# A change to a kernel

A Trainium2 kernel in raw Bass. Each change is traced through the code before it is run; then its result is given, and at the end why.

## The inputs

The reference program's inputs, by name, type and shape:

~~~text
x: float32 [2, 1024, 256]
ctx_768: float32 [2, 154, 192]
mask_BxS2_bf1: bool [2, 154]
g_xattn: float32 [4]
g_ffn: float32 [4]
L0_xattn_Wq: float32 [256, 256]
L0_xattn_Wk: float32 [192, 256]
L0_xattn_Wv: float32 [192, 256]
L0_xattn_Wo: float32 [256, 256]
L0_ffn_cn_w1: float32 [256, 256]
L0_ffn_cn_b1: float32 [256]
L0_ffn_cn_w2: float32 [256, 128]
L0_ffn_cn_b2: float32 [128]
L0_ffn_cn_w3: float32 [128, 64]
L0_ffn_cn_b3: float32 [64]
L0_ffn_cn_w4: float32 [64, 1]
L0_ffn_cn_b4: float32 [1]
L0_ffn_gc_w1: float32 [256, 128]
L0_ffn_gc_b1: float32 [128]
L0_ffn_gc_w2: float32 [128, 64]
L0_ffn_gc_b2: float32 [64]
L0_ffn_gc_w3: float32 [64, 1]
L0_ffn_gc_b3: float32 [1]
L0_ffn_adaptive_range: float32 [1]
L1_xattn_Wq: float32 [256, 512]
L1_xattn_Wk: float32 [192, 512]
L1_xattn_Wv: float32 [192, 512]
L1_xattn_Wout: float32 [512, 256]
L1_xattn_bout: float32 [256]
L1_ffn_w1: float32 [1024, 256]
L1_ffn_b1: float32 [1024]
L1_ffn_w2: float32 [256, 1024]
L1_ffn_b2: float32 [256]
L2_xattn_wq: float32 [256, 256]
L2_xattn_bq: float32 [256]
L2_xattn_wk: float32 [192, 256]
L2_xattn_bk: float32 [256]
L2_xattn_wv: float32 [192, 256]
L2_xattn_bv: float32 [256]
L2_xattn_wo: float32 [256, 256]
L2_xattn_bo: float32 [256]
L2_ffn_Wr: float32 [256, 8]
L2_ffn_br: float32 [8]
L2_ffn_W1: float32 [8, 256, 512]
L2_ffn_b1: float32 [8, 512]
L2_ffn_W2: float32 [8, 512, 256]
L2_ffn_b2: float32 [8, 256]
L3_xattn_Wq: float32 [256, 256]
L3_xattn_bq: float32 [256]
L3_xattn_Wk: float32 [192, 256]
L3_xattn_bk: float32 [256]
L3_xattn_Wv: float32 [192, 256]
L3_xattn_bv: float32 [256]
L3_xattn_Wo: float32 [256, 256]
L3_xattn_bo: float32 [256]
L3_xattn_ln_gamma: float32 [256]
L3_xattn_ln_beta: float32 [256]
L3_ffn_router_w: float32 [256, 16]
L3_ffn_router_b: float32 [16]
L3_ffn_w_gate: float32 [16, 256, 352]
L3_ffn_w_up: float32 [16, 256, 352]
L3_ffn_w_down: float32 [16, 352, 256]
L3_ffn_sw_gate: float32 [256, 352]
L3_ffn_sw_up: float32 [256, 352]
L3_ffn_sw_down: float32 [352, 256]
~~~

## The kernel

This version passes the check below. Parts that the changes do not touch are left out, as marked.

~~~python
import concourse.bass as bass
from concourse import mybir
from contextlib import ExitStack
F32 = mybir.dt.float32
BF16 = mybir.dt.bfloat16
U32 = mybir.dt.uint32
U8 = mybir.dt.uint8
ALU = mybir.AluOpType
ACT = mybir.ActivationFunctionType
AX = mybir.AxisListType
RMAX = bass.bass_isa.ReduceOp.max
P = 128
B, S, D = 2, 1024, 256
T = B * S
NT = T // P
CH = 512
NC = T // CH
TPC = CH // P
CPB = NC // B
DK = D // P
M, CD = 154, 192
MR = M - P
BIG = float(2.0 ** 100)
ROUND = 12582912.0
PHASES = 8
HEADS = {0: (16, 16), 1: (8, 64), 2: (16, 16), 3: (16, 16)}
E2, H2 = 8, 512
E3, F3 = 16, 352
CAP = 320
F3T = [128, 128, 96]
# ... lines 31 to 34 left out
        self.banks, self.filled, self.read, self.order, self.emptied = banks, filled, read, {}, 0
    def take(self, pe, *key):
        i = len(self.order)
        assert key not in self.order, key
        self.order[key] = i
        if i >= len(self.banks):
            pe.wait_ge(self.read, i - len(self.banks) + 1)
        return self.banks[i % len(self.banks)]
    def n(self, *key):
        return self.order[key] + 1
    def get(self, eng, *key):
        assert self.order[key] == self.emptied, (key, self.order[key], self.emptied)
        self.emptied += 1
        eng.wait_ge(self.filled, self.order[key] + 1)
        return self.banks[self.order[key] % len(self.banks)]
class Steps:
    def __init__(self, eng, sem):
        self.eng, self.sem, self.count = eng, sem, 0
    def did(self, ins):
        self.count += 1
        ins.then_inc(self.sem, 1)
        return self.count
    def wait(self, count=None):
        self.eng.wait_ge(self.sem, self.count if count is None else count)
# ... lines 59 to 63 left out
    def take(self, shape, dt=F32):
        n = 1
        for s in shape:
            n *= s
        words = n if dt in (F32, U32) else (n + 1) // 2 if dt == BF16 else (n + 3) // 4
        ap = self.t[:, self.at:self.at + words]
        self.at += (words + 7) // 8 * 8
        assert self.at <= self.words, (self.at, self.words)
        if dt != F32:
            ap = ap.bitcast(dt)[:, 0:n]
        if len(shape) > 1:
            names = "abcd"[:len(shape)]
            ap = ap.rearrange("p (" + " ".join(names) + ") -> p " + " ".join(names),
                              **{k: s for k, s in zip(names, shape)})
        return ap
def bc(ap, shape):
    return ap.broadcast_to(shape)
def build(nc, A, out):
    ctx = ExitStack()
    with ctx:
        def sb(name, shape, dt=F32):
            return ctx.enter_context(nc.sbuf_tensor(name, shape, dt))
# ... lines 86 to 88 left out
        RA = Ring(banks[0:2], sem("a_bank_filled"), sem("a_bank_read"))
        RB = Ring(banks[2:4], sem("b_bank_filled"), sem("b_bank_read"))
        RC = Ring(banks[4:8], sem("c_bank_filled"), sem("c_bank_read"))
        X = sb("X", [P, NT, D])
        ident = sb("ident", [P, P])
        identb = sb("identb", [P, P], BF16)
        ones = sb("ones", [P, P])
        zeros = sb("zeros", [P, D])
        before = sb("before", [P, P], BF16)
        onesb = sb("onesb", [P, P], BF16)
        hmask = {16: sb("hmask16", [P, 8]), 64: sb("hmask64", [P, 2])}
        sel = sb("sel", [65, 16, P], BF16)
        selr = sb("selr", [65, 4, 4, 32], BF16)
        sgn = sb("sgn", [P, 1])
        nhalf = sb("nhalf", [P, NT])
        iota = sb("iota", [P, 16])
        gates = sb("gates", [P, 8])
        tg = sb("tg", [P, 8])
        ctxT = sb("ctxT", [P, 2, B * M])
# ... lines 108 to 116 stand in the diff
        consts = sem("constants_made")
        tg_made = sem("gates_made")
        ctxT_made = sem("context_transposed")
        ln_stats = sem("ln_statistics")
        ln_rstd = sem("ln_rstd_made")
        ln_y = sem("ln_normalised")
# ... lines 123 to 159 left out
        zero_made = sem("zeros_made")
# ... lines 161 to 172 left out
        ph = []
        loads = []
# ... lines 175 to 178 left out
        def kin(ap):
            return ap.rearrange("(k p) n -> p k n", p=P)
        def ctxw(w, dst):
            return [(dst[:, 0, :], w[0:P, :]), (dst[0:CD - P, 1, :], w[P:CD, :])]
        for L in range(4):
            H, hd = HEADS[L]
            HD = H * hd
            MT, hpm, G = HD // P, P // hd, H // 4
# ... lines 187 to 190 left out
            pre = f"L{L}_xattn_"
            nm = dict(Wq="wq", Wk="wk", Wv="wv", Wo="wo") if L == 2 else dict(Wq="Wq", Wk="Wk", Wv="Wv", Wo="Wo")
            if L == 1:
                nm["Wo"] = "Wout"
            ld = []
# ... lines 196 to 202 stand in the diff
            if L == 2:
                v["bq"], v["bk"], v["bv"], v["bo"] = w.take((DK,)), w.take((DK,)), w.take((HD,)), w.take((D,))
                ld += [(v["bq"], col(A[pre + "bq"], DK)), (v["bk"], col(A[pre + "bk"], DK)),
                       (v["bv"], row(A[pre + "bv"], HD)), (v["bo"], row(A[pre + "bo"], D))]
            if L == 1:
                v["bo"] = w.take((D,))
                ld.append((v["bo"], row(A[pre + "bout"], D)))
            if L == 3:
# ... lines 211 to 236 stand in the diff
                ctxN = scratch.take((2 * B, CD))
                v["sel"] = scratch.take((B * H, P), BF16)
                v["selr"] = scratch.take((B * 4, 4, 32), BF16)
# ... lines 240 to 252 left out
            pre = f"L{L}_ffn_"
            v = dict()
            ld = []
# ... lines 256 to 350 left out
        def lnorm(p, c):
            return NC * p + c + 1
# ... lines 353 to 366 left out
        def _(pe):
# ... lines 368 to 374 left out
            def attention(p, L):
                v = ph[p]
                H, hd, MT, hpm, G, HD = (v[k] for k in ("H", "hd", "MT", "hpm", "G", "HD"))
                pe.wait_ge(w_loaded[p], 16 * len(loads[p]))
                if L == 0:
                    pe.wait_ge(consts, NCONST)
                    pe.wait_ge(in_loaded, 16 * NIN)
                    for b in range(B):
# ... lines 383 to 386 left out
                        pe.transpose(bk[0:CD - P, 160 + P:160 + M], ctxN[0:MR, B + b, P:CD],
                                     ident[0:MR, 0:MR]).then_inc(RA.filled, 1)
# ... lines 389 to 414 left out
                for what, c in ATT:
                    b = c // CPB
                    cs = slice(c * CH, (c + 1) * CH)
                    if what == "front":
                        transpose_y(p, v, c)
                        pe.wait_ge(RA.read, RA.n(p, "yT", c, DK - 1))
                        if L == 3:
# ... lines 422 to 430 stand in the diff
                            for m in range(MT):
                                bk = RA.take(pe, p, "q", c, m)
                                for i in range(TPC):
                                    last = pe.transpose(bk[:, i * P:(i + 1) * P],
                                                        v["Y"][:, TPC * c + i, m * P:(m + 1) * P], ident[:])
                                last.then_inc(RA.filled, 1)
                            continue
# ... lines 438 to 444 stand in the diff
                        pe.wait_ge(kz_made, sum(B * ph[2 * l]["MT"] for l in range(L + 1)))
                        if L == 0:
                            pe.wait_ge(mb_made, 1)
                        for i in range(TPC):
                            q0 = c * CH + i * P
# ... lines 450 to 461 left out
                    elif what == "back":
                        pe.wait_ge(kr_made, sum(B * ph[2 * l]["MT"] for l in range(L + 1)))
                        if L == 3:
                            pe.wait_ge(RA.read, RA.n(p, "q", c, MT - 1))
                            pe.wait_ge(kz_made, sum(B * ph[2 * l]["MT"] for l in range(L + 1)))
                        pe.wait_ge(v_made, 4 * (L + 1))
                        if L < 3:
                            pe.wait_ge(RB.read, RB.n(p, "mxs", c, TPC - 1, MT - 1, (hpm - 1) // 3 * 3))
                            bk = RB.take(pe, p, "mx", c)
                            for i in range(TPC):
                                last = pe.transpose(bk[0:H, i * P:(i + 1) * P], v["mx"][:, TPC * c + i, :], ident[:])
# ... lines 473 to 479 stand in the diff
                                    h = 4 * g + j
                                    bk = RC.take(pe, p, "s", c, g, j)
                                    last = pe.matmul(bk[:], v["Kz"][:, (h // hpm) * B + b, h % hpm, 0:P], v["QT"][:, h // hpm, cs],
                                                     start=True, stop=L == 3)
# ... lines 484 to 497 stand in the diff
                                    o = (m - mts[0]) * n
                                    h0 = (4 * g) % hpm
                                    last = pe.matmul(bk[o:o + n, :],
                                                     v["Kr"][:, m * B + b, h0:h0 + n // 32, :].rearrange("p h k -> p (h k)"),
                                                     v["QT"][:, m, cs], start=L == 3, stop=True)
                                last.then_inc(RC.filled, 1)
                            if g > 0:
# ... lines 505 to 544 stand in the diff
                pe.wait_ge(w_loaded[p], 16 * len(loads[p]))
                for c in range(NC):
# ... lines 547 to 559 left out
                for r in range(3):
                    for c in range(NC):
                        cs = slice(c * CH, (c + 1) * CH)
# ... lines 563 to 570 left out
                    for c in range(NC):
                        cs = slice(c * CH, (c + 1) * CH)
# ... lines 573 to 577 left out
                    for c in range(NC):
                        cs = slice(c * CH, (c + 1) * CH)
                        pe.wait_ge(RC.read, RC.n(p, r, "l2", c))
                        bk = RC.take(pe, p, r, "l3", c)
                        pe.matmul(bk[0:64, :], v["w3"][:], v["h2"][:, cs], start=True, stop=True).then_inc(RC.filled, 1)
                    for c in range(NC):
# ... lines 584 to 590 stand in the diff
                        bk = RB.take(pe, p, "fin", c, q)
                        for i in range(2):
                            t = (2 * c + q) * 2 + i
                            for k in range(DK):
                                last = pe.transpose(bk[:, i * D + k * P:i * D + (k + 1) * P], st[1][:, k, t * P:(t + 1) * P], ident[:])
                        last.then_inc(RB.filled, 1)
            def quantised(p):
# ... lines 598 to 625 left out
                for c in range(NC):
                    cs = slice(c * CH, (c + 1) * CH)
# ... lines 628 to 657 left out
            def dense_experts(p):
# ... lines 659 to 676 left out
                for what, e, c in expert_order(E):
                    s = e % 3
                    hs = (e * NC + c) % 3
                    cs = slice(c * CH, (c + 1) * CH)
# ... lines 681 to 691 left out
                    for q in range(2):
                        bk = RB.take(pe, p, "dn", e, c, q)
                        for i in range(2):
                            tt = q * 2 + i
# ... lines 696 to 699 left out
            def routed_experts(p):
# ... lines 701 to 719 left out
                for what, e, c in expert_order(1):
# ... lines 721 to 724 left out
                    for q in range(2):
                        bk = RB.take(pe, p, "dn", E3, c, q)
                        for i in range(2):
                            tt = q * 2 + i
# ... lines 729 to 773 left out
        def _(act):
            st = Steps(act, act_st)
            act.wait_ge(in_loaded, 16 * NIN)
            act.activation(tg[:], gates[:], ACT.Tanh).then_inc(tg_made, 1)
# ... lines 778 to 784 stand in the diff
                if L == 0:
                    for b in range(B):
                        bk = RA.get(act, p, "ctx", b)
                        act.activation(ctxT[:, 0, b * M:(b + 1) * M], bk[:, 0:M], ACT.Copy)
                        act.activation(ctxT[0:CD - P, 1, b * M:(b + 1) * M], bk[0:CD - P, 160:160 + M], ACT.Copy)\
                           .then_inc(RA.read, 1)
                if L == 2:
                    act.wait_ge(w_loaded[p], 16 * len(loads[p]))
                if L == 3:
# ... lines 794 to 802 left out
                    act.sem_inc(kss_made, 1)
                for what, c in ATT:
                    cs = slice(c * CH, (c + 1) * CH)
                    if what == "front":
                        yT(p, v, c)
                        if L == 3:
# ... lines 809 to 815 left out
                            act.sem_inc(qss_made, 1)
# ... lines 817 to 823 left out
                    elif what == "back":
                        for g in range(G):
                            n = c * G + g
                            if n >= v["NPT"]:
                                pc, pg = divmod(n - v["NPT"], G)
                                act.wait_ge(RB.filled, RB.n(p, "av", pc, pg) if hd == 16 else RB.n(p, "av", pc, pg, TPC - 1))
                            for j in range(5):
# ... lines 831 to 837 stand in the diff
            def coupling(p):
                v = ph[p]
                act.wait_ge(w_loaded[p], 16 * len(loads[p]))
                for c in range(NC):
                    yT(p, v, c)
# ... lines 843 to 848 left out
                for r in range(3):
# ... lines 850 to 854 left out
                    for c in range(NC):
                        bk = RC.get(act, p, r, "l2", c)
                        act.activation(v["h2"][:, c * CH:(c + 1) * CH], bk[:], ACT.Gelu, bias=v["b2"][:]).then_inc(RC.read, 1)
# ... lines 858 to 864 left out
            def quantised(p):
                v = ph[p]
                for d in range(DK):
                    bk = RA.get(act, p, "w1T", d)
                    act.activation(v["w1T"][:, d, :], bk[:].bitcast(BF16), ACT.Copy).then_inc(RA.read, 1)
                for d in range(DK):
                    bk = RA.get(act, p, "w2T", d)
                    act.activation(v["w2T"][:, :, d * P:(d + 1) * P],
                                   bk[:].bitcast(BF16).rearrange("p (f j) -> p f j", j=P), ACT.Copy).then_inc(RA.read, 1)
                for c in range(NC):
                    bk = RA.get(act, p, "xT", c)
                    act.activation(v["xT"][:, :, c * CH:(c + 1) * CH],
                                   bk[:].bitcast(BF16).rearrange("p (d j) -> p d j", d=DK), ACT.Copy).then_inc(RA.read, 1)
# ... lines 878 to 899 left out
            def routed_experts(p):
# ... lines 901 to 915 left out
                def tokens_of(e):
                    for d in range(DK):
                        bk = RA.get(act, p, "xeT", e, d)
                        act.activation(v["xeT"][:, e % 2 * DK + d, :], bk[:, 0:CAP], ACT.Copy).then_inc(RA.read, 1)
                tokens_of(0)
                for e in range(E3):
# ... lines 922 to 932 left out
                    act.activation(v["ye"][0:n, e % 3, 2, :], bk[0:n, 0:D], ACT.Copy).then_inc(RC.read, 1)
# ... lines 934 to 948 left out
        def _(pool):
            st = Steps(pool, pool_st)
            for a in (ident, identb, sel, selr):
                st.did(pool.memset(a[:], 0.0))
# ... lines 953 to 959 stand in the diff
                st.did(pool.affine_select(out=a[:], in_=a[:], compare_op=ALU.not_equal, fill=1.0, base=0,
                                          pattern=[[-1, P]], channel_multiplier=1))
# ... lines 962 to 982 left out
            pool.sem_inc(consts, NCONST)
            def norm(p, v):
                for c in range(NC):
                    ts = slice(TPC * c, TPC * (c + 1))
                    pool.wait_ge(ln_stats, lnorm(p, c))
                    st.did(pool.tensor_scalar(rstd[:, ts], mv[:, ts, 1], 1e-5, None, ALU.add))
# ... lines 989 to 998 stand in the diff
                for c in range(NC):
                    a = X[:, TPC * c:TPC * (c + 1), :]
                    last = pool.tensor_tensor(a, a, bc(row.unsqueeze(1), (P, TPC, D)), ALU.add)
                last.then_inc(xbias, 1)
            def attention(p, L):
                v = ph[p]
                H, hd, MT, hpm, G = (v[k] for k in ("H", "hd", "MT", "hpm", "G"))
                st.did(pool.memset(v["V"][:], 1.0))
                st.did(pool.memset(v["Vr"][:], 0.0))
                st.did(pool.memset(v["Kr"][:], 0.0))
                if L == 3:
# ... lines 1010 to 1022 stand in the diff
                    pool.sem_inc(kn_clear, 1)
                norm(p, v)
                if L == 3:
# ... lines 1026 to 1036 left out
                    pool.sem_inc(kn_made, 1)
                base = sum(B * ph[2 * l]["MT"] for l in range(L))
                def last_keys():
                    for n in range(MT * B):
                        pool.wait_ge(kz_made, base + n + 1)
                        pool.tensor_copy(v["Kr"][:, n, :, 0:MR], v["Kz"][:, n, :, P:M]).then_inc(kr_made, 1)
                def queries(c):
# ... lines 1044 to 1050 left out
                        last = pool.tensor_scalar(v["Y"][:, t, :], v["Qp"][:, t, :], v["rs"][:, t:t + 1], None, ALU.mult)
# ... lines 1052 to 1054 left out
                    pool.tensor_tensor(a, a, bc(v["bo"][:].unsqueeze(1), (P, TPC, D)), ALU.add).then_inc(qbo_made, 1)
# ... lines 1056 to 1080 left out
            for p in range(NPH):
# ... lines 1082 to 1094 left out
                if L == 3:
# ... lines 1096 to 1099 left out
                    pool.wait_ge(ln_y, lnorm(p, NC - 1))
                    for t in range(NT):
                        for k in range(2):
                            i = 2 * t + k
                            pool.indirect_dma_start(x_slots, bass.IndirectOffsetOnAxis(ap=v["sidx"][:, i:i + 1], axis=0),
                                                    v["Y"][:, t, :], None).then_inc(scattered, 16)
# ... lines 1106 to 1108 left out
                    for t in range(NT):
                        for k in range(2):
                            i = 2 * t + k
                            dst = (v["Y"] if k == 0 else v["yk"])[:, t, :]
# ... lines 1113 to 1116 left out
        def _(dve):
            st = Steps(dve, dve_st)
# ... lines 1119 to 1132 stand in the diff
            def over(p):
                dve.wait_ge(RB.read, RB.emptied)
                dve.sem_inc(phase_over, 1)
            def attention(p, L):
                v = ph[p]
                H, hd, MT, hpm, G, HD = (v[k] for k in ("H", "hd", "MT", "hpm", "G", "HD"))
                dve.wait_ge(w_loaded[p], 16 * len(loads[p]))
# ... lines 1140 to 1143 left out
                if L in (1, 2):
                    dve.tensor_scalar(v["gbo"][:], v["bo"][:], tg[:, L:L + 1], None, ALU.mult).then_inc(gbo_made, 1)
# ... lines 1146 to 1152 stand in the diff
                        bk = RB.get(dve, p, "k", m)
                        if L == 2:
                            ins = dve.tensor_scalar(v["KTs"][:, m, :], bk[:, 0:B * M], v["bk"][:, m:m + 1], None, ALU.add)
                        elif L == 0:
# ... lines 1157 to 1160 left out
                        dve.wait_ge(RB.read, RB.emptied)
                        for b in range(B):
                            dve.tensor_tensor(v["Kz"][:, m * B + b, :, :],
                                              bc(v["KTs"][:, m, b * M:(b + 1) * M].unsqueeze(1), (P, hpm, M)),
                                              bc(hmask[hd][:].unsqueeze(2), (P, hpm, M)), ALU.mult).then_inc(kz_made, 1)
                def values():
                    for b in range(B):
# ... lines 1168 to 1176 left out
                        dve.sem_inc(RB.read, 1)
                        dve.sem_inc(v_made, 1)
# ... lines 1179 to 1189 left out
                        dve.sem_inc(RB.read, 1)
                        dve.sem_inc(v_made, 1)
                if L < 3:
                    keys()
                    if L == 0:
                        for b in range(B):
                            st.did(dve.tensor_copy(v["sel"][0:65, b * H:(b + 1) * H, :], sel[:]))
                            st.did(dve.tensor_copy(v["selr"][0:65, b * 4:(b + 1) * 4, :, :], selr[:]))
# ... lines 1198 to 1200 left out
                            st.did(dve.tensor_copy(v["sel"][64:65, b * H:(b + 1) * H, :],
                                                   bc(v["mb"][64:65, b, 0:P].unsqueeze(1), (1, H, P))))
                            st.did(dve.tensor_copy(v["selr"][64:65, b * 4:(b + 1) * 4, :, 0:MR]
                                                   .rearrange("p g j k -> p (g j) k"),
                                                   bc(v["mb"][64:65, b, P:M].unsqueeze(1), (1, 16, MR))))
                        st.wait()
                        dve.sem_inc(sel0_made, 1)
# ... lines 1208 to 1216 left out
                for what, c in ATT:
                    if what == "front":
                        if L == 3:
                            for q in range(2):
                                bk = RB.get(dve, p, "qp", c, q)
                                t = (2 * c + q) * 2
                                dve.tensor_tensor(v["Qp"][:, t:t + 2, :], bk[:].rearrange("p (t d) -> p t d", t=2),
                                                  bc(v["bq"][:].unsqueeze(1), (P, 2, D)), ALU.add).then_inc(RB.read, 1)
# ... lines 1225 to 1234 left out
                    elif what == "back":
                        if L < 3:
                            bk = RB.get(dve, p, "mx", c)
                            st.did(dve.tensor_scalar(v["negm"][0:H, c, :], bk[0:H, :], -1.0, None, ALU.mult))
                            st.wait()
# ... lines 1240 to 1255 stand in the diff
                            dve.wait_ge(xbias, XB[p])
                        if L < 3:
# ... lines 1258 to 1266 left out
                        dve.wait_ge(RB.read, RB.emptied)
# ... lines 1268 to 1280 left out
                if L == 3:
                    st.wait()
# ... lines 1283 to 1290 stand in the diff
                st.did(dve.tensor_scalar(v["hb"][:, 1:2], v["gb3"][:], 0.5, None, ALU.mult))
                for c in range(NC):
                    for d in range(DK):
                        dve.wait_ge(RA.read, RA.n(p, "yT", c, d))
# ... lines 1295 to 1308 left out
                for r in range(3):
                    old, new = s2[r % 2], s2[(r + 1) % 2]
                    for c in range(NC):
                        cs = slice(c * CH, (c + 1) * CH)
# ... lines 1313 to 1323 left out
                        dve.tensor_tensor(new[:, 1, cs], old[:, 1, cs], w, ALU.subtract).then_inc(state_made, 1)
# ... lines 1325 to 1327 left out
                        bk = RB.get(dve, p, "fin", c, q)
                        add_out(p, bk, 2 * c + q, tg[:, 4:5], False).then_inc(RB.read, 1)
# ... lines 1330 to 1336 stand in the diff
                    st.wait()
                    st.did(dve.tensor_scalar(v[sw][:], v[sw][:], 1e-8, 1.0 / 127.0, ALU.max, ALU.mult))
                    st.wait()
                    st.did(dve.reciprocal(v[iw][:], v[sw][:]))
# ... lines 1341 to 1348 left out
                dve.sem_inc(wq_made, 1)
# ... lines 1350 to 1352 left out
                dve.sem_inc(diag_made, 1)
                bk = RB.get(dve, p, "sw2r")
                dve.tensor_copy(v["sw2r"][:], bk[:, 0:D]).then_inc(RB.read, 1)
                def scale(n):
                    st.wait()
                    dve.sem_inc(xmax_made, 1)
# ... lines 1359 to 1363 left out
                for c in range(NC):
                    dve.wait_ge(ln_y, lnorm(p, c))
# ... lines 1366 to 1369 left out
                for c in range(NC):
# ... lines 1371 to 1375 left out
                    dve.tensor_scalar(v["xi"][:, TPC * c:TPC * (c + 1), :], a, ROUND, None, ALU.subtract).then_inc(xi_made, 1)
# ... lines 1377 to 1393 left out
                for c in range(NC):
# ... lines 1395 to 1399 left out
                    if c == 0:
# ... lines 1401 to 1414 left out
                        dve.sem_inc(rows_made, 1)
                dve.wait_ge(xbias, XB[p])
                for c in range(NC):
                    for q in range(2):
                        bk = RB.get(dve, p, "dn", c, q)
                        o = v["dn"][:, q, :, :]
                        dve.tensor_tensor(o, bk[:].rearrange("p (t d) -> p t d", t=2),
                                          bc(v["rowT"][:].unsqueeze(1), (P, 2, D)), ALU.mult).then_inc(RB.read, 1)
                        dve.wait_ge(RB.read, RB.emptied)
# ... lines 1424 to 1427 left out
            def experts(p, L):
                v = ph[p]
# ... lines 1430 to 1436 stand in the diff
                    dve.tensor_tensor(v["lg"][:, TPC * c:TPC * (c + 1), :],
                                      bk[:, 0:TPC * E].rearrange("p (t e) -> p t e", e=E),
                                      bc(v["br"][:].unsqueeze(1), (P, TPC, E)), ALU.add).then_inc(RB.read, 1)
                dve.wait_ge(RB.read, RB.emptied)
                if L == 3:
# ... lines 1442 to 1445 left out
                    dve.sem_inc(ex_ready, 1)
                    dve.wait_ge(ex_made, 2)
                    st.did(dve.tensor_reduce(r[:, 0, :], v["pre"][:], AX.X, ALU.add))
# ... lines 1449 to 1464 left out
                if L == 2:
                    st.did(dve.tensor_tensor(r[:, 0, :], v["top"][:, :, 1], v["top"][:, :, 0], ALU.subtract))
                    st.wait()
                    dve.sem_inc(ex_ready, 1)
# ... lines 1469 to 1500 left out
                st.did(dve.tensor_tensor(v["G"][:], v["oh"][:], v["oh2"][:], ALU.add))
                st.wait()
                st.did(dve.tensor_scalar(v["G"][:], v["G"][:], gate, None, ALU.mult))
# ... lines 1504 to 1524 left out
            def routed(p, v, gate, g0, g1):
                bk = RB.get(dve, p, "pos")
                st.did(dve.tensor_copy(v["pre"][:], bk[:, 0:NT * E3].rearrange("p (t e) -> p t e", e=E3)))
# ... lines 1528 to 1530 left out
                    st.did(dve.tensor_tensor(v[oh][:], v[oh][:], v["pre"][:], ALU.mult))
# ... lines 1532 to 1537 left out
                st.did(dve.tensor_scalar(v["slot"][:], v["pk"][:], float(CAP), None, ALU.is_lt))
# ... lines 1539 to 1554 left out
                st.did(dve.scalar_tensor_tensor(X[:], v["Y"][:], gate, X[:], ALU.mult, ALU.add))
# ... lines 1556 to 1575 left out
                dve.wait_ge(RB.read, RB.emptied)
                for t in range(NT):
                    if t % 2 == 0:
                        dve.wait_ge(gathered[t // 2], 16 * 4)
                    for k in range(2):
                        src = (v["Y"] if k == 0 else v["yk"])[:, t, :]
                        st.did(dve.scalar_tensor_tensor(X[:, t, :], src, v["wk"][:, t, k:k + 1], X[:, t, :], ALU.mult, ALU.add))
                        st.wait()
                    if t % TPC == TPC - 1:
                        dve.sem_inc(x_out, 1)
# ... lines 1586 to 1597 left out
        @block.sync
        def _(sp):
# ... lines 1600 to 1606 stand in the diff
            for b in range(B):
                sp.dma_start(ctxN[:, b, :], A["ctx_768"][b, 0:P, :]).then_inc(in_loaded, 16)
                sp.dma_start(ctxN[0:MR, B + b, :], A["ctx_768"][b, P:M, :]).then_inc(in_loaded, 16)
            sp.dma_start(gates[:, 0:4], row(A["g_xattn"], 4)).then_inc(in_loaded, 16)
            sp.dma_start(gates[:, 4:8], row(A["g_ffn"], 4)).then_inc(in_loaded, 16)
            load(0)
            if NPH == 8:
                sp.wait_ge(zero_made, 1)
                sp.dma_start(x_slots[0:E3 * CAP, :].rearrange("(p n) d -> p n d", p=P),
                             bc(zeros[:].unsqueeze(1), (P, E3 * CAP // P, D))).then_inc(slots_clear, 16)
            for p in range(1, NPH):
# ... lines 1618 to 1622 left out
                sp.wait_ge(phase_over, p)
                pre = f"L{L}_ffn_"
                if L == 2:
                    for e in range(E2):
                        s = e % 3
                        if e >= 3:
                            sp.wait_ge(RB.filled, RB.n(p, "dn", e - 3, NC - 1, 1))
                        sp.dma_start(v["W1"][:, s], kin(A[pre + "W1"][e])).then_inc(ew_loaded[L][s], 16)
# ... lines 1631 to 1633 left out
                def expert_weights(i):
                    s, e = i % 3, i - 1
                    if i == 3:
                        sp.wait_ge(RB.filled, RB.n(p, "dn", E3, NC - 1, 1))
                    elif i > 3:
                        sp.wait_ge(RC.filled, RC.n(p, "dn", e - 3, 1))
                    g, u, d = (A[pre + n][e] if i else A[pre + "s" + n] for n in ("w_gate", "w_up", "w_down"))
                    for dst, src in ((v["Wg"][:, s], kin(g)), (v["Wu"][:, s], kin(u)),
                                     (v["Wd"][:, s, 0:2], d[0:2 * P, :].rearrange("(m p) n -> p m n", p=P)),
                                     (v["Wd"][0:F3 - 2 * P, s, 2], d[2 * P:F3, :])):
                        sp.dma_start(dst, src).then_inc(ew_loaded[L][s], 16)
                def expert_tokens(e):
                    if e >= 3:
                        sp.wait_ge(RA.filled, RA.n(p, "xeT", e - 3, DK - 1))
# ... lines 1648 to 1689 left out
~~~

## The check

Each version is built for the chip and then run in the instruction-level simulator with its race detector on. The run must end, and the outputs must be finite and agree with the reference within bounds. A version can fail by a data race, a semaphore race, a deadlock, NaN or inf, wrong values, a read of memory that it has not written, or a refusal by the build. The simulator fills memory that was never written with NaN and refuses most reads of bytes that still belong to an earlier tile.

## Change 1, to the kernel above

~~~diff
--- before.py
+++ after.py
@@ -108,9 +108,10 @@
         stats = sb("stats", [P, NT, 6])
         mv = sb("mv", [P, NT, 2])
         rstd = sb("rstd", [P, NT])
+        WoP = sb("WoP", [P, 4, D])
         WA = 4864
         warena = [Arena(sb(f"weights{i}", [P, WA]), WA) for i in range(2)]
-        SA = 35900
+        SA = 35500
         scratch = Arena(sb("scratch", [P, SA]), SA)
         w_loaded = [sem(f"weights_loaded_{p}") for p in range(8)]
         in_loaded = sem("inputs_loaded")
@@ -196,7 +197,8 @@
             v["Wq"] = w.take((DK, HD))
             v["Wk"] = w.take((2, HD))
             v["Wv"] = w.take((2, HD))
-            v["Wo"] = w.take((MT, D))
+            v["vw"] = 32 if hd == 16 else hd + 1
+            v["Wo"] = WoP if hd == 16 else w.take((MT, D))
             ld += ctxw(A[pre + nm["Wk"]], v["Wk"])
             ld += ctxw(A[pre + nm["Wv"]], v["Wv"])
             ld.append((v["Wq"], kin(A[pre + nm["Wq"]])))
@@ -211,26 +213,32 @@
                 for k, s in (("bq", "bq"), ("bk", "bk"), ("bv", "bv"), ("bo", "bo"), ("lg", "ln_gamma"), ("lb", "ln_beta")):
                     v[k] = w.take((D,))
                     ld.append((v[k], row(A[pre + s], D)))
-            ld.append((v["Wo"], kin(A[pre + nm["Wo"]]) if MT == 2 else
-                       A[pre + nm["Wo"]].rearrange("(k p) n -> p k n", p=P)))
             if L == 0:
                 v["m8"] = w.take((B * M,), U8)
                 ld.append((v["m8"], bc(A["mask_BxS2_bf1"].rearrange("(o b) k -> o (b k)", o=1), (P, B * M))))
                 v["m01"] = w.take((B * M,))
                 v["mb"] = w.take((B, M), BF16)
+            if hd == 16:
+                wo = A[pre + nm["Wo"]].rearrange("(g j d) n -> j d g n", j=4, d=hd)
+                ld += [(WoP[32 * j:32 * j + hd, :, :], wo[j]) for j in range(4)]
+            else:
+                ld.append((v["Wo"], A[pre + nm["Wo"]].rearrange("(k p) n -> p k n", p=P)))
             v["Y"] = scratch.take((NT, D))
-            v["yT"] = scratch.take((DK, T))
+            v["yT"] = scratch.take((DK, CH))
             v["QT"] = scratch.take((MT, T))
             v["Kz"] = scratch.take((MT * B, hpm, M))
             v["Kr"] = scratch.take((MT * B, hpm, 32))
-            v["V"] = scratch.take((B, H, hd + 1))
-            v["Vr"] = scratch.take((B, G, 4, hd + 1))
+            v["V"] = scratch.take((B, H, v["vw"]))
+            v["Vr"] = scratch.take((B, G, 4, v["vw"]))
             v["KTs"] = scratch.take((MT, B * M))
             v["NPT"] = 2 if L in (1, 3) else 3
             v["PT"] = scratch.take((v["NPT"], 5, CH))
-            v["O"] = scratch.take((2, TPC, HD)) if L != 3 else scratch.take((1, TPC, HD))
-            v["NO"] = 2 if L != 3 else 1
-            v["rden"] = scratch.take((2, 16))
+            if hd == 16:
+                v["OT"] = scratch.take((G, CH))
+                v["rden"] = scratch.take((2, CH))
+            else:
+                v["O"] = scratch.take((2, TPC, HD))
+                v["rden"] = scratch.take((2, 16))
             v["mx"] = scratch.take((NT, H))
             v["negm"] = scratch.take((NC, CH), BF16)
             if L == 0:
@@ -422,9 +430,9 @@
                             for q in range(2):
                                 bk = RB.take(pe, p, "qp", c, q)
                                 for i in range(2):
-                                    t = (2 * c + q) * 2 + i
+                                    tt = 2 * q + i
                                     for k in range(DK):
-                                        last = pe.matmul(bk[:, i * D:(i + 1) * D], v["yT"][:, k, t * P:(t + 1) * P],
+                                        last = pe.matmul(bk[:, i * D:(i + 1) * D], v["yT"][:, k, tt * P:(tt + 1) * P],
                                                          v["Wq"][:, k, :], start=k == 0, stop=k == DK - 1)
                                 last.then_inc(RB.filled, 1)
                             pe.wait_ge(qn_made, c + 1)
@@ -438,7 +446,7 @@
                         for m in range(MT):
                             bk = RA.take(pe, p, "q", c, m)
                             for k in range(DK):
-                                last = pe.matmul(bk[:], v["Wq"][:, k, m * P:(m + 1) * P], v["yT"][:, k, cs],
+                                last = pe.matmul(bk[:], v["Wq"][:, k, m * P:(m + 1) * P], v["yT"][:, k, :],
                                                  start=k == 0, stop=k == DK - 1)
                             last.then_inc(RA.filled, 1)
                         pe.wait_ge(RA.read, RA.n(p, "q", c, MT - 1))
@@ -473,7 +481,6 @@
                             last.then_inc(RB.filled, 1)
                         if L == 0:
                             pe.wait_ge(sel0_made, 1)
-                        KM = 65 if L == 0 else 64
                         for g in range(G + 1):
                             if g < G:
                                 for j in range(4):
@@ -484,14 +491,14 @@
                                     if L < 3:
                                         if g == 0 and j == 0:
                                             pe.wait_ge(RB.read, RB.n(p, "mx", c))
-                                        s = v["sel"][0:KM, b * H + h, :] if L == 0 else sel[0:KM, h, :]
-                                        last = pe.matmul(bk[:], s, v["negm"][0:KM, c, :], start=False, stop=True)
+                                        s = v["sel"][0:65, b * H + h, :] if L == 0 else sel[0:65, h, :]
+                                        last = pe.matmul(bk[:], s, v["negm"][0:65, c, :], start=False, stop=True)
                                     last.then_inc(RC.filled, 1)
                                 bk = RC.take(pe, p, "s", c, g, 4)
                                 mts = sorted({(4 * g + j) // hpm for j in range(4)})
                                 if L < 3:
-                                    s = v["selr"][0:KM, b * 4 + g, :, :] if L == 0 else selr[0:KM, g, :, :]
-                                    pe.matmul(bk[:], s.rearrange("p j k -> p (j k)"), v["negm"][0:KM, c, :],
+                                    s = v["selr"][0:65, b * 4 + g, :, :] if L == 0 else selr[0:65, g, :, :]
+                                    pe.matmul(bk[:], s.rearrange("p j k -> p (j k)"), v["negm"][0:65, c, :],
                                               start=True, stop=False)
                                 for m in mts:
                                     n = P // len(mts)
@@ -505,40 +512,46 @@
                                 gg = g - 1
                                 slot = (c * G + gg) % v["NPT"]
                                 pe.wait_ge(RC.read, RC.n(p, "s", c, gg, 4))
+                                if hd == 16:
+                                    bk = RB.take(pe, p, "av", c, gg)
+                                    for j in range(4):
+                                        pe.matmul(bk[32 * j:32 * (j + 1), :], v["V"][:, b, 4 * gg + j, :],
+                                                  v["PT"][:, slot, j, :], start=True, stop=False)
+                                    for j in range(4):
+                                        last = pe.matmul(bk[32 * j:32 * (j + 1), :], v["Vr"][:, b, gg, j, :],
+                                                         v["PT"][:, slot, 4, :], start=False, stop=True)
+                                    last.then_inc(RB.filled, 1)
+                                    continue
                                 w = hd + 1
                                 for i in range(TPC):
-                                    if hd == 16:
-                                        bk = RB.take(pe, p, "av", c, gg) if i == 0 else bk
-                                        o = i * 4 * w
-                                    else:
-                                        bk = RB.take(pe, p, "av", c, gg, i)
-                                        o = 0
+                                    bk = RB.take(pe, p, "av", c, gg, i)
                                     qs = slice(i * P, (i + 1) * P)
-                                    pe.matmul(bk[:, o:o + 4 * w], v["PT"][:, slot, 4, qs],
+                                    pe.matmul(bk[:, 0:4 * w], v["PT"][:, slot, 4, qs],
                                               v["Vr"][:, b, gg, :, :].rearrange("p j d -> p (j d)"), start=True, stop=False)
                                     for j in range(4):
-                                        last = pe.matmul(bk[:, o + j * w:o + (j + 1) * w], v["PT"][:, slot, j, qs],
+                                        last = pe.matmul(bk[:, j * w:(j + 1) * w], v["PT"][:, slot, j, qs],
                                                          v["V"][:, b, 4 * gg + j, :], start=False, stop=j == 3)
-                                    if hd != 16 or i == TPC - 1:
-                                        last.then_inc(RB.filled, 1)
+                                    last.then_inc(RB.filled, 1)
                     else:
                         if hd == 16:
                             pe.wait_ge(RB.read, RB.n(p, "av", c, G - 1))
+                            outs = [v["OT"][:, g, :] for g in range(G)]
                         else:
                             pe.wait_ge(RB.read, RB.n(p, "av", c, G - 1, TPC - 1))
-                        for m in range(MT):
-                            bk = RA.take(pe, p, "oT", c, m)
-                            for i in range(TPC):
-                                last = pe.transpose(bk[:, i * P:(i + 1) * P], v["O"][:, c % v["NO"], i, m * P:(m + 1) * P], ident[:])
-                            last.then_inc(RA.filled, 1)
-                        pe.wait_ge(RA.read, RA.n(p, "oT", c, MT - 1))
+                            for m in range(MT):
+                                bk = RA.take(pe, p, "oT", c, m)
+                                for i in range(TPC):
+                                    last = pe.transpose(bk[:, i * P:(i + 1) * P], v["O"][:, c % 2, i, m * P:(m + 1) * P], ident[:])
+                                last.then_inc(RA.filled, 1)
+                            pe.wait_ge(RA.read, RA.n(p, "oT", c, MT - 1))
+                            outs = [v["QT"][:, m, cs] for m in range(MT)]
                         for q in range(2):
                             bk = RB.take(pe, p, "out", c, q)
                             for i in range(2):
-                                t = (2 * c + q) * 2 + i
-                                for m in range(MT):
-                                    last = pe.matmul(bk[:, i * D:(i + 1) * D], v["QT"][:, m, t * P:(t + 1) * P],
-                                                     v["Wo"][:, m, :], start=m == 0, stop=m == MT - 1)
+                                tt = 2 * q + i
+                                for m, o in enumerate(outs):
+                                    last = pe.matmul(bk[:, i * D:(i + 1) * D], o[:, tt * P:(tt + 1) * P],
+                                                     v["Wo"][:, m, :], start=m == 0, stop=m == len(outs) - 1)
                             last.then_inc(RB.filled, 1)
             def coupling(p):
                 v = ph[p]
@@ -584,7 +597,7 @@
                         cs = slice(c * CH, (c + 1) * CH)
                         pe.wait_ge(RC.read, RC.n(p, r, "l3", c))
                         bk = RC.take(pe, p, r, "l4", c)
-                        pe.matmul(bk[:], v["w4r"][0:64], v["h3"][0:64, cs], start=True, stop=True).then_inc(RC.filled, 1)
+                        pe.matmul(bk[:], v["w4r"][:], v["h3"][:, cs], start=True, stop=True).then_inc(RC.filled, 1)
                 for c in range(NC):
                     pe.wait_ge(state_made, NC * 2 + c + 1)
                     for q in range(2):
@@ -778,7 +791,8 @@
             def yT(p, v, c):
                 for d in range(DK):
                     bk = RA.get(act, p, "yT", c, d)
-                    act.activation(v["yT"][:, d, c * CH:(c + 1) * CH], bk[:], ACT.Copy).then_inc(RA.read, 1)
+                    o = v["yT"][:, d, :] if p % 2 == 0 else v["yT"][:, d, c * CH:(c + 1) * CH]
+                    act.activation(o, bk[:], ACT.Copy).then_inc(RA.read, 1)
             def attention(p, L):
                 v = ph[p]
                 H, hd, MT, hpm, G, HD = (v[k] for k in ("H", "hd", "MT", "hpm", "G", "HD"))
@@ -831,7 +845,7 @@
                                 bk = RC.get(act, p, "s", c, g, j)
                                 act.activation(v["PT"][:, n % v["NPT"], j, :], bk[:], ACT.Exp, scale=float(hd) ** -0.5)\
                                    .then_inc(RC.read, 1)
-                    else:
+                    elif hd == 64:
                         for m in range(MT):
                             bk = RA.get(act, p, "oT", c, m)
                             act.activation(v["QT"][:, m, cs], bk[:], ACT.Copy).then_inc(RA.read, 1)
@@ -953,7 +967,8 @@
             for a in (hmask[16], hmask[64], before, ones, sgn):
                 st.did(pool.memset(a[:], 1.0))
             st.did(pool.memset(nhalf[:], -0.5))
-            pool.memset(zeros[:], 0.0).then_inc(zero_made, 1)
+            pool.memset(zeros[:], 0.0)
+            pool.memset(WoP[:], 0.0).then_inc(zero_made, 1)
             st.did(pool.memset(onesb[:], 1.0))
             st.wait()
             for a in (ident, identb):
@@ -989,10 +1004,7 @@
                     st.wait()
                     st.did(pool.tensor_tensor(rstd[:, ts], rstd[:, ts], nhalf[:, ts], ALU.pow))
                     st.wait()
-                    for t in range(TPC * c, TPC * (c + 1)):
-                        last = pool.tensor_scalar(v["Y"][:, t, :], X[:, t, :], mv[:, t, 0:1], rstd[:, t:t + 1],
-                                                  ALU.subtract, ALU.mult)
-                    last.then_inc(ln_y, 1)
+                    pool.sem_inc(ln_rstd, 1)
             def add_row(row, made, n, p):
                 pool.wait_ge(ln_y, lnorm(p, NC - 1))
                 pool.wait_ge(made, n)
@@ -1010,13 +1022,13 @@
                     st.did(pool.memset(v["ss"][:], 1.0))
                     st.did(pool.memset(v["Kp"][:], 0.0))
                 else:
-                    st.did(pool.memset(v["negm"][0:64], 0.0))
+                    st.did(pool.memset(v["negm"][0:65], 0.0))
                     if L == 0:
                         st.wait()
                         st.did(pool.memset(v["negm"][64:65], 1.0))
                 for j in range(4):
                     st.wait()
-                    st.did(pool.memset(v["Vr"][32 * j:32 * j + MR, :, :, j, hd:hd + 1], 1.0))
+                    st.did(pool.memset(v["Vr"][32 * j:32 * j + MR, :, :, j, hd:v["vw"]], 1.0))
                 st.wait()
                 pool.sem_inc(kv_clear, 1)
                 if L == 3:
@@ -1119,14 +1131,21 @@
             dve.wait_ge(in_loaded, 16 * NIN)
             dve.wait_ge(tg_made, 1)
             dve.wait_ge(consts, NCONST)
-            def x_stats(p):
-                for c in range(NC):
-                    for t in range(TPC * c, TPC * (c + 1)):
-                        st.did(dve.bn_stats(stats[:, t, :], X[:, t, :]))
-                    st.wait()
-                    for t in range(TPC * c, TPC * (c + 1)):
-                        last = dve.bn_aggr(mv[:, t, :], stats[:, t, :])
-                    last.then_inc(ln_stats, 1)
+            def x_norm(p):
+                for c in range(NC + 1):
+                    if c < NC:
+                        for t in range(TPC * c, TPC * (c + 1)):
+                            st.did(dve.bn_stats(stats[:, t, :], X[:, t, :]))
+                        st.wait()
+                        for t in range(TPC * c, TPC * (c + 1)):
+                            last = dve.bn_aggr(mv[:, t, :], stats[:, t, :])
+                        last.then_inc(ln_stats, 1)
+                    if c:
+                        dve.wait_ge(ln_rstd, lnorm(p, c - 1))
+                        for t in range(TPC * (c - 1), TPC * c):
+                            last = dve.tensor_scalar(ph[p]["Y"][:, t, :], X[:, t, :], mv[:, t, 0:1], rstd[:, t:t + 1],
+                                                     ALU.subtract, ALU.mult)
+                        last.then_inc(ln_y, 1)
             def add_out(p, bk, q, scalar, end):
                 a = X[:, 2 * q:2 * q + 2, :]
                 return dve.scalar_tensor_tensor(a, bk[:].rearrange("p (t d) -> p t d", t=2), scalar, a, ALU.mult, ALU.add)
@@ -1146,7 +1165,7 @@
                 if L == 3:
                     st.did(dve.tensor_scalar(v["lg"][:], v["lg"][:], tg[:, L:L + 1], None, ALU.mult))
                     dve.tensor_scalar(v["gb"][:], v["lb"][:], tg[:, L:L + 1], None, ALU.mult).then_inc(gbo_made, 1)
-                x_stats(p)
+                x_norm(p)
                 dve.wait_ge(kv_clear, L + 1)
                 def keys():
                     for m in range(MT):
@@ -1240,16 +1259,23 @@
                             dve.scalar_tensor_tensor(v["negm"][32:32 + H, c, :], bk[0:H, :], -1.0, v["negm"][0:H, c, :],
                                                      ALU.mult, ALU.subtract).then_inc(RB.read, 1)
                         for g in range(G):
-                            for i in range(1 if hd == 16 else TPC):
-                                nq = TPC if hd == 16 else 1
-                                bk = RB.get(dve, p, "av", c, g) if hd == 16 else RB.get(dve, p, "av", c, g, i)
-                                a = bk[:, 0:nq * 4 * (hd + 1)].rearrange("p (q j d) -> p q j d", j=4, d=hd + 1)
-                                r = v["rden"][:, RB.emptied % 2, 0:nq * 4].rearrange("p (q j) -> p q j", j=4)
-                                st.did(dve.reciprocal(r, a[:, :, :, hd]))
+                            if hd == 16:
+                                bk = RB.get(dve, p, "av", c, g)
+                                r = v["rden"][:, g % 2, :]
+                                st.did(dve.stream_shuffle(r, bk[:], [16 + i % 16 for i in range(32)]))
                                 st.wait()
-                                o = v["O"][:, c % v["NO"], i:i + nq, g * 4 * hd:(g + 1) * 4 * hd]\
-                                    .rearrange("p q (j d) -> p q j d", j=4)
-                                dve.tensor_tensor(o, a[:, :, :, 0:hd], bc(r.unsqueeze(3), (P, nq, 4, hd)), ALU.mult)\
+                                st.did(dve.reciprocal(r, r))
+                                st.wait()
+                                dve.tensor_tensor(v["OT"][:, g, :], bk[:], r, ALU.mult).then_inc(RB.read, 1)
+                                continue
+                            for i in range(TPC):
+                                bk = RB.get(dve, p, "av", c, g, i)
+                                a = bk[:, 0:4 * (hd + 1)].rearrange("p (j d) -> p j d", j=4)
+                                r = v["rden"][:, i % 2, 0:4]
+                                st.did(dve.reciprocal(r, a[:, :, hd]))
+                                st.wait()
+                                o = v["O"][:, c % 2, i, g * 4 * hd:(g + 1) * 4 * hd].rearrange("p (j d) -> p j d", j=4)
+                                dve.tensor_tensor(o, a[:, :, 0:hd], bc(r.unsqueeze(2), (P, 4, hd)), ALU.mult)\
                                    .then_inc(RB.read, 1)
                     else:
                         if L in (1, 2):
@@ -1283,8 +1309,10 @@
                 over(p)
             def coupling(p):
                 v = ph[p]
-                x_stats(p)
+                x_norm(p)
                 dve.wait_ge(w_loaded[p], 16 * len(loads[p]))
+                st.did(dve.memset(v["w4r"][64:P], 0.0))
+                st.did(dve.memset(v["h3"][64:P], 0.0))
                 st.did(dve.tensor_copy(v["w4r"][0:64], bc(v["w4"][0:64], (64, P))))
                 st.did(dve.tensor_copy(v["g3r"][0:64], bc(v["g3"][0:64], (64, P))))
                 st.did(dve.tensor_scalar(v["hb"][:, 0:1], v["b4"][:], 0.5, None, ALU.mult))
@@ -1330,7 +1358,7 @@
                 over(p)
             def quantised(p):
                 v = ph[p]
-                x_stats(p)
+                x_norm(p)
                 dve.wait_ge(w_loaded[p], 16 * len(loads[p]))
                 for w, n, sw, iw, wi in (("w1", FT1, "sw1", "iw1", "wi1"), ("w2", DK, "sw2", "iw2", "wi2")):
                     st.did(dve.tensor_reduce(v[sw][:], v[w][:], AX.X, ALU.max, apply_absolute_value=True))
@@ -1430,7 +1458,7 @@
                 E = E2 if L == 2 else E3
                 r = v["r"]
                 gate = tg[:, 4 + L:5 + L]
-                x_stats(p)
+                x_norm(p)
                 dve.wait_ge(w_loaded[p], 16 * len(loads[p]))
                 for c in range(NC):
                     bk = RB.get(dve, p, "lg", c)
@@ -1600,7 +1628,9 @@
             def load(p):
                 if p >= 2:
                     sp.wait_ge(phase_over, p - 1)
-                for dst, src in loads[p]:
+                for i, (dst, src) in enumerate(loads[p]):
+                    if p == 0 and i == len(loads[p]) - 4:
+                        sp.wait_ge(zero_made, 1)
                     sp.dma_start(dst, src, allow_slow_non_contiguous=True).then_inc(w_loaded[p], 16)
             x_v = A["x"].rearrange("b (t p) d -> p (b t) d", p=P)
             sp.dma_start(X[:], x_v).then_inc(in_loaded, 16)
~~~

### Trace

1. Hunks in order.
- Buffers: `WoP` [128,4,256] F32 added; `SA` 35900 to 35500.
- Layout: `vw` is 32 for hd 16 and 65 for hd 64; `Wo` becomes `WoP` for L0, L2 and L3, with four strided loads; `yT` shrinks to one 512-token chunk; `V` and `Vr` widen; `OT` and a wide `rden` replace `O` for hd 16.
- PE: `yT` is indexed inside the chunk; selector matmuls always use 65 rows; `av` for hd 16 makes transposed 32-row outputs; `oT` is dropped for hd 16; `l4` uses 128 rows.
- ACT: `yT` target changes; `oT` evacuation only for hd 64.
- Pool: `WoP` memset carries `zero_made`; the normalise moves away and `ln_rstd` is incremented; `negm` clear covers 65 rows; ones fill `hd:vw`.
- DVE: `x_norm`, shuffle plus reciprocal, and `w4r`/`h3` clears.
- SP: a `zero_made` wait inside `load(0)`.

2. Does SBUF still hold everything? Words per partition from printed allocations: X 4096, ident 128, identb 64, ones 128, zeros 256, before 64, onesb 64, hmasks 10, sel 1024, selr 256, sgn/nhalf/iota/gates/tg 49, ctxT 616, stats/mv/rstd 144, WoP 1024, weights 9728, scratch 35500. The sum is 53151 words, or 212604 bytes, against about 212,800 (the Trainium skill's SBUF page gives about 208 KiB usable). The margin is about 200 bytes. Rounding each tensor to 32 bytes adds 68, so it still fits. Allocations in lines left out cannot be counted.

3. Does the scratch arena fit? L0, as far as printed: Y 4096, yT 1024, QT 4096, Kz 4928, Kr 1024, V 1024, Vr 1024, KTs 616, PT 7680, OT 2048, rden 1024, mx 256, negm 1024, ctxN 768, sel 2048, selr 512: 33192, below 35500, apart from `mb`-like items held in the weight arena. L1: about 30000. L3: the printed common part is 27304; its own extras are left out, and its net change is -3072+1024+992+480+480 = -96. The full L3 and FFN totals cannot be formed.

4. Can chunk c+1 overwrite `yT` while PE still reads chunk c? PE issues `transpose_y(p, v, c)` and then the q (or qp) matmuls. The transposes of c+1 come after those matmuls. ACT writes only after `RA.get(act, p, "yT", c, d)` waits on `RA.filled`, posted by the c+1 transposes. The Trainium skill's TensorE page says matmuls start and complete in program order, so the reads are over. For L3 the reads are the qp matmuls with `tt = 2*q+i`, 0 to 3, inside 512 columns.

5. Are the new `av` groups legal in one bank? For j = 0..3, the output is `bk[32*j:32*(j+1), :]`, with K=128, M=32 and N=512, one full bank. Each start=True clears only its own quadrant, by the PSUM page, so four open groups coexist. Then `Vr[:, b, gg, j, :]` adds with start=False. `Vr` is nonzero only on rows 32j to 32j+25, so it selects head j's tail keys in `PT[..., 4, :]`. All share the full row tile, and column tiles hold disjoint partitions.

6. Which rows hold the denominator? `V` is set to 1.0 and columns 16..31 are meant to stay ones; `Vr` gets ones in `hd:v["vw"]` on the proper rows. The writes of `values()` are left out; they serve 0:hd as the old width hd+1 required. Rows 32j+16..32j+31 therefore hold the same sum. The mask `[16 + i % 16 ...]` puts it on all 32 rows of each quadrant. The reciprocal waits on `st`, and so does the multiply, so the same-engine read-after-write is covered. The multiply has one PSUM input and one SBUF input, which is legal. Rows 16..31 of `OT` come out as 1, finite.

7. Who zeroes the matching rows of `WoP`? Pool does, then `zero_made`; SP waits at `i == len(loads[0]) - 4`, and the four `WoP` loads are the last entries printed in `ld`. Row 32j+d, column g receives source row 64g+16j+d, which is head 4g+j: the same place as `OT[32j+d, g]`. PE waits for all of `w_loaded[p]`, so memset and loads are ordered before its read. The `zeros` memset has no increment now; each Pool core finishes its share before the next instruction's, and the `WoP` memset completes only when all cores do, so `zero_made` covers both.

8. Is `WoP` reloaded too early? Its phases are 0, 4 and 6. `load(4)` waits for `phase_over` 3 and `load(6)` for 5, meaning phases 0..4 are over. Closed by `sp.wait_ge(phase_over, p - 1)`.

9. `OT` has a single copy; can back c+1 write it while out c reads? The old L3 used one `O` copy under the same `ATT`, so out c must precede back c+1 in that list. PE then fills `av(c+1, 0)` after the out matmuls of c, and DVE writes only after that fill. In the other direction, PE waits `RB.read` at `av(c, G-1)`, incremented by the multiply that writes `OT`. For hd 16 both PE and ACT drop `oT`, so ring `RA` keeps matching order. `PT` reuse still waits on `RB.n(p, "av", pc, pg)`, posted by the last `Vr` matmul.

10. Can `x_norm` deadlock? DVE now waits for `ln_rstd`. At c=0 it posts stats 0; at c=1 it posts stats 1 and waits NC*p+1; at c=4 it only normalises chunk 3, waiting NC*p+4. Pool's `norm` needs only `ln_stats`, and in attention it is preceded only by memsets in the printed lines. `kv_clear` comes before `norm`, and DVE waits for it after. For FFN phases the Pool call is left out. `add_row` waits on `ln_y`, which DVE posts before further work.

11. Is `Y` safe with DVE as writer? DVE reaches it after its own `over(p-1)`, with all out banks filled and read, and after Pool's `rstd`. `rstd` of the next phase is written only after the next `ln_stats`, later in DVE's FIFO. L3's Pool rewrite of `Y` follows `Qp` from DVE.

12. Does the 65-row selector read unwritten memory? `negm[0:65]` is cleared; L0 then sets row 64 to 1.0 after `st.wait()`. For L1 and L2 row 64 is zero, while `sel` and `selr` are fully initialised by Pool, so the extra term is zero.

13. The `l4` matmul reads rows 64..127 of `w4r` and `h3`. DVE zeroes both at phase start, before the copies and state writes that PE's rounds depend on; ACT writes only rows 0:64. Zero times zero is added. The exact DVE-to-PE wait before round 0 is partly left out, yet `w4r[0:64]` needs the same one and is issued later on the same FIFO.

14. Weighing: no printed line yields a certain fault. The remaining exposure is unseen space totals and the builder's treatment of the shuffle from PSUM. The riskiest new access is the single `OT` copy, closed by `RB.get(dve, p, "av", c, gg)` following the out matmuls, with `pe.wait_ge(RB.read, RB.n(p, "av", c, G - 1))` on the other side. The forecast is a pass.

Verdict before the run: it passes the check (chance of passing: 77 in 100).

### Result

The version passed the check.

## Why change 1 passed

A near version failed with a data race:

~~~text
RaceCondition: Single-core race (core 0)
WRITE(WoP) without proper synchronization with prior op WRITE(WoP) which is Pool instruction #16, but this WRITE is only synchronized with Pool instructions through #4. The current op is SDMA packets on HWDGE queue of SP (qSPDynamicHW) engines 0,1,2,3,4,5,6,7,8,9,10,11,12,13,14,15 (#12 on engine 0).
Prior Instruction I-1352 :  PL Memset out=[dt.float32@WoP_set:[[1024, 128], [1, 1024]]] mode=Const constant=0  update:S[zeros_made]++1
[cut]
~~~

From that version to this one:

~~~diff
--- before.py
+++ after.py
@@ -23,5 +23,5 @@
 BIG = float(2.0 ** 100)
 ROUND = 12582912.0
-PHASES = 1
+PHASES = 8
 HEADS = {0: (16, 16), 1: (8, 64), 2: (16, 16), 3: (16, 16)}
 E2, H2 = 8, 512
@@ -214,4 +214,9 @@
                     v[k] = w.take((D,))
                     ld.append((v[k], row(A[pre + s], D)))
+            if L == 0:
+                v["m8"] = w.take((B * M,), U8)
+                ld.append((v["m8"], bc(A["mask_BxS2_bf1"].rearrange("(o b) k -> o (b k)", o=1), (P, B * M))))
+                v["m01"] = w.take((B * M,))
+                v["mb"] = w.take((B, M), BF16)
             if hd == 16:
                 wo = A[pre + nm["Wo"]].rearrange("(g j d) n -> j d g n", j=4, d=hd)
@@ -219,9 +224,4 @@
             else:
                 ld.append((v["Wo"], A[pre + nm["Wo"]].rearrange("(k p) n -> p k n", p=P)))
-            if L == 0:
-                v["m8"] = w.take((B * M,), U8)
-                ld.append((v["m8"], bc(A["mask_BxS2_bf1"].rearrange("(o b) k -> o (b k)", o=1), (P, B * M))))
-                v["m01"] = w.take((B * M,))
-                v["mb"] = w.take((B, M), BF16)
             v["Y"] = scratch.take((NT, D))
             v["yT"] = scratch.take((DK, CH))
@@ -1629,6 +1629,6 @@
                 if p >= 2:
                     sp.wait_ge(phase_over, p - 1)
-                for dst, src in loads[p]:
-                    if p == 0 and dst is loads[0][-4][0]:
+                for i, (dst, src) in enumerate(loads[p]):
+                    if p == 0 and i == len(loads[p]) - 4:
                         sp.wait_ge(zero_made, 1)
                     sp.dma_start(dst, src, allow_slow_non_contiguous=True).then_inc(w_loaded[p], 16)
~~~

The weakest place is the first fill of `WoP`. Pool zeroes all of it, and four strided SP loads then write 16 rows of each 32-row group. The rule comes from the message: the load must be ordered after the memset by a wait, and only `sp.wait_ge(zero_made, 1)` does that, met by the increment on `pool.memset(WoP[:], 0.0)`.

In this version `m8` is appended before the `wo` loads, so the printed `ld` for L0 ends with j = 0, 1, 2, 3. `i == len(loads[p]) - 4` is therefore j = 0, and SP waits before the first of them.

In the near version the `m8` entry came after the four. The fourth entry from the end was then j = 1, so the j = 0 load was issued before the wait. The message shows just that: an SP write of `WoP` against the Pool memset that updates `zeros_made`, synchronised only through Pool #4. It does not name j, but j = 0 is the only `WoP` load that the printed order puts before the wait. Replacing `dst is loads[0][-4][0]` by an index picks the same position; the moved `m8` lines are what put that position on j = 0. No run of the old test with the new order is shown.

Later reloads of `WoP` follow `sp.wait_ge(phase_over, p - 1)`.

On a chip. No chip run of this version is shown, and a pass in the simulator leaves that open.

The trace in hindsight. The forecast was right. Step 7 decided it: it places the wait at `i == len(loads[0]) - 4` and notes that the four `WoP` loads are the last entries printed. The recount gives 53151 words and 212604 bytes in step 2, and 33192, 30000, 27304 and -96 in step 3.

Step 14 ranked the single `OT` copy as riskiest, while the near version broke at `WoP`, which step 7 had closed. Steps 2 and 3 left unseen allocations open, step 6 rested on the unseen body of `values()`, step 10 on the unseen Pool call for the FFN phases, and step 13 partly on an unseen PE wait. The pass settles these for the check, and also the builder's acceptance of the shuffle from PSUM.

To carry over. When one wait inside a load loop is placed by counting from the end of the list, write out the list in append order and check that the counted entry is the first load into the buffer another engine clears.
